# A change to a kernel

A Trainium2 kernel in raw Bass for eight cores. Each change is traced through the code before it is run; then its result is given, and at the end why.

## The inputs

From the reference program:

~~~python
kernel_name = 'mk_sandwich_d2_jaxref_1024_3e81e3'
~~~

The reference program's inputs, by name, type and shape, before any split over the cores:

~~~text
L0_attn_x: float32 [8, 4096, 1024]
L0_attn_gamma: float32 [1024]
L0_attn_w_qkv: float32 [3072, 1024]
L0_attn_w_out: float32 [1024, 1024]
L0_ffn_rhs: float32 [1024, 1024]
L1_attn_gamma: float32 [1024]
L1_attn_w_qkv: float32 [3072, 1024]
L1_attn_w_out: float32 [1024, 1024]
L1_ffn_qweights: int32 [6, 1024, 1024]
L1_ffn_scales: float32 [6, 1024, 64]
L1_ffn_biases: float32 [6, 1024]
L1_ffn_lora_a: float32 [6, 32, 1024]
L1_ffn_lora_b: float32 [6, 1024, 32]
L1_ffn_ln_gamma: float32 [3, 1024]
L1_ffn_ln_beta: float32 [3, 1024]
~~~

## The kernel

This version passes the check below. Parts that the changes do not touch are left out, as marked.

~~~python
import numpy as np
import ml_dtypes
import concourse.bass as bass
import concourse.mybir as mybir
from concourse.bass_utils import run_bass_kernel_spmd
F32 = mybir.dt.float32
BF16 = mybir.dt.bfloat16
I32 = mybir.dt.int32
AF = mybir.ActivationFunctionType
ALU = mybir.AluOpType
AX = mybir.AxisListType
BF = ml_dtypes.bfloat16
SEQ = 4096
D = 1024
NT = SEQ // 128
# ... lines 16 to 18 left out
NF = D // 128
SCALE_ATTN = float(DH) ** -0.5
C1 = float(np.sqrt(128.0))
MAGIC = 12582912.0
# ... lines 23 to 25 left out
class Prog:
# ... lines 27 to 55 left out
        self.dc = 0
# ... lines 57 to 62 left out
    def c(self, name):
        return self.counts.get(name, 0)
    def add(self, eng, fn, waits=(), inc=None, dma=False, chain=True):
        amt = 16 if dma else 1
        incs = inc if isinstance(inc, (list, tuple)) else ([inc] if inc else [])
        out = []
        for s in incs:
            self.sem(s)
            self.counts[s] += amt
            out.append((s, amt))
        ws = [(s, v) for (s, v) in waits if s is not None and v > 0]
        for s, _ in ws:
            self.sem(s)
        self.steps.append((eng, fn, ws, out[:1], dma, chain))
        for extra in out[1:]:
            self.steps.append((eng, _nop, [], [extra], False, True))
        return self.counts[incs[0]] if incs else 0
    def barrier(self):
        ws = [(s, self.c(s)) for s in self.counts if self.c(s) > 0]
        for eng in self.ENGINES:
            self.add(eng, _nop, waits=ws)
    def emit(self):
        steps = self.steps
        with self.nc.Block() as block:
            for eng_name in self.ENGINES:
                def mk(name):
                    def f(eng):
                        hw = {}
                        own = {}
                        for (e, fn, waits, incs, dma, chain) in steps:
# ... lines 93 to 100 left out
                            for (s, v) in waits:
# ... lines 102 to 116 left out
class Mem:
    def __init__(self, nc):
# ... lines 119 to 130 left out
        self.epscol = A("epscol", [128, 1], F32)
        self.eps11 = A("eps11", [1, 1], F32)
        self.cols = A("cols", [128, 16], F32)
# ... lines 134 to 174 left out
        self.qT = A("qT", [128, 8, 512], BF16, alias="xnT", sub=8192)
# ... lines 176 to 188 left out
        self.ps2 = [nc.alloc_psum_tensor(f"pp{i}", [128, 1024], F32) for i in range(4)]
        self.pf = [self.ps2[i // 2][:, i % 2 * 512:(i % 2 + 1) * 512] for i in range(6)]
        self.pb32 = [self.ps2[3][:, i * 512:(i + 1) * 512] for i in range(2)]
        self.pb = [b.bitcast(BF16).rearrange("p (a b) -> p a b", b=128) for b in self.pb32]
    def _at(self, name, shape, dtype, alias=None, sub=0):
        esize = {F32: 4, BF16: 2, I32: 4}[dtype]
        nbytes = int(np.prod(shape[1:])) * esize
# ... lines 196 to 203 left out
def col(M, i):
    return M.cols[:, i:i + 1]
def col2(M, i):
    return M.cols2[:, i:i + 1]
def emit_consts(p, M, io):
    nc = p.nc
    idb = nc.inline_tensor(np.eye(128, dtype=BF), "identb_c")
    p.add("sync", lambda e: e.dma_start(out=M.ident_bf[:], in_=idb.ap()),
          inc="dc", dma=True)
    p.add("vector", lambda e: e.memset(M.ones_col[:], 1.0), inc="vc")
    p.add("vector", lambda e: e.memset(M.onesK1[:], 1.0), inc="vc")
    p.add("vector", lambda e: e.memset(M.ones128[:], 1.0), inc="vc")
    p.add("vector", lambda e: e.memset(M.epscol[:], 1e-5), inc="vc")
    p.add("vector", lambda e: e.memset(M.eps11[:], 1e-5), inc="vc")
    for key, dst in (("gcols", M.gcol), ("lgcols", M.lgcol), ("lbcols", M.lbcol),
                     ("bcols", M.bcol)):
        if key in io:
            p.add("sync", lambda e, ap=io[key], dst=dst: e.dma_start(out=dst[:], in_=ap),
                  inc="dc", dma=True)
    p.dc = p.c("dc")
    p.vc = p.c("vc")
def engine_queues(p):
    def PE(fn, *waits, inc=False):
        p.add("tensor", fn, waits=[w for w in waits if w], inc="mm" if inc else None)
        return ("mm", p.c("mm"))
    def DV(fn, *waits):
        return ("ve", p.add("vector", fn, waits=[w for w in waits if w], inc="ve"))
    def AC(fn, *waits):
        return ("ae", p.add("scalar", fn, waits=[w for w in waits if w], inc="ae", chain=False))
    def GP(fn, *waits):
        return ("ge", p.add("gpsimd", fn, waits=[w for w in waits if w], inc="ge"))
    def DMA(out, in_, sem, *waits):
        v = p.add("sync", lambda e: e.dma_start(out=out, in_=in_),
                  waits=[w for w in waits if w], inc=sem, dma=True, chain=False)
        return (sem, v)
    return PE, DV, AC, GP, DMA
def rsqrt_eps(DV, var, y, vh, t, *waits):
    DV(lambda e: e.tensor_scalar(vh, var, 1e-5, -0.5, ALU.add, ALU.mult), *waits)
    DV(lambda e: e.tensor_scalar(y.bitcast(I32), vh.bitcast(I32), -0.5, 519526879.0,
                                 ALU.mult, ALU.add))
    for _ in range(3):
# ... lines 245 to 250 stand in the diff
        self.end = nc.sbuf_top
        self.at = {}
        def put(name, shape, dt, at=None):
            nonlocal off
            size = int(np.prod(shape[1:])) * {F32: 4, BF16: 2, I32: 4}[dt]
            o = off if at is None else at
            t = nc.alloc_sbuf_tensor_at("s_" + name, shape, dt, offset=o)
            if at is None:
                off += (size + 31) & ~31
            assert o + size <= self.end, (name, o + size, self.end)
            self.at[name] = o
            return t, o
        self.kT, okT = put("kT", [128, 8, 4096], BF16)
        self.v, ov = put("v", [128, 32, 1024], BF16)
        self.bst, _ = put("bst", [128, 2, 2, 6], F32)
        self.mv, _ = put("mv", [128, 2, 2], F32)
        self.r8, _ = put("r8", [128, 4], F32)
        self.y8, _ = put("y8", [128, 4], F32)
        self.t8, _ = put("t8", [128, 4], F32)
        self.cf, _ = put("cf", [128, 2, 2], F32)
        self.kmax, _ = put("kmax", [128, 8, 8], F32)
        self.qmax, _ = put("qmax", [128, 8, 8], F32)
# ... lines 273 to 278 stand in the diff
        self.xnT, oxn = put("xnT", [128, 2, 8, 512], BF16)
# ... lines 280 to 286 stand in the diff
        self.wo = self.wq
        self.wost = [put(f"wost{i}", [128, 1024], F32, at=(owk if i < 4 else owv) + i % 4 * 4096)[0]
                     for i in range(8)]
# ... lines 290 to 300 stand in the diff
    PE, DV, AC, GP, DMA = engine_queues(p)
    def rsqrt(v, y, t, n):
        v, y, t = v[:, 0:n], y[:, 0:n], t[:, 0:n]
        DV(lambda e: e.tensor_scalar(t.bitcast(I32), v.bitcast(I32), 1, None,
                                     ALU.logical_shift_right))
        DV(lambda e: e.tensor_scalar(y.bitcast(I32), t.bitcast(I32), -1.0, 1597463007.0,
                                     ALU.mult, ALU.add))
        for _ in range(3):
            DV(lambda e: e.tensor_mul(t, y, y))
            DV(lambda e: e.tensor_mul(t, t, v))
            DV(lambda e: e.tensor_scalar(t, t, -0.5, 1.5, ALU.mult, ALU.add))
            tok = DV(lambda e: e.tensor_mul(y, y, t))
        return tok
    pf = [t[:] for t in M.pf]
    DV(lambda e: e.memset(S.sel[:, 0, :], 1.0 / 32.0))
    sel_ok = DV(lambda e: e.memset(S.sel[:, 1, :], 1.0 / 128.0))
    gq_ok = DV(lambda e: e.tensor_scalar(S.gq[:], gc, SCALE_ATTN, None, ALU.mult), ("dc", p.dc))
    x_free = [None, None, None]
    x_in = {}
    def load_x(t):
        b = t % 3
        x_in[t] = DMA(S.x[:, b, :], x_src[t * 128:(t + 1) * 128, :], f"sx{b}", x_free[b])
# ... lines 323 to 326 left out
    def prep_stats(t0):
        for i in (0, 1):
            xs = S.x[:, (t0 + i) % 3, :]
            for hf in (0, 1):
                DV(lambda e, xs=xs, i=i, hf=hf: e.bn_stats(
                    S.bst[:, i, hf, :], xs[:, hf * 512:(hf + 1) * 512]), x_in[t0 + i])
            DV(lambda e, i=i: e.bn_aggr(S.mv[:, i, :], S.bst[:, i, :, :]))
        r8, y8, cf = S.r8, S.y8, S.cf
        DV(lambda e: e.tensor_scalar(r8[:, 0:2], S.mv[:, :, 1], 1e-5, None, ALU.add))
        DV(lambda e: e.tensor_copy(r8[:, 2:4], S.mv[:, :, 1]))
# ... lines 337 to 339 left out
        DV(lambda e: e.tensor_scalar(r8[:, 2:4], r8[:, 2:4], 32.0, 1e-12, ALU.mult, ALU.max))
        DV(lambda e: e.reciprocal(r8[:, 0:2], r8[:, 2:4]))
        DV(lambda e: e.tensor_mul(r8[:, 0:2], r8[:, 0:2], y8[:, 0:2]))
        DV(lambda e: e.tensor_scalar(cf[:, :, 1], r8[:, 0:2], 32.0, None, ALU.mult))
        for i in (0, 1):
            t, b = t0 + i, (t0 + i) % 3
            tok = DV(lambda e, i=i, b=b: e.tensor_scalar(
                S.prep[:, i, :], S.x[:, b, :], S.mv[:, i, 0:1], cf[:, i, 1:2],
                ALU.subtract, ALU.mult), prep_free[i])
            x_free[b] = tok
            applied[t] = tok
            if t + 3 < NT:
                load_x(t + 3)
    xn_ready = {}
    def transposes(t):
        C, i, s = t // 4, t % 2, (t // 4) % 2
        for j in range(NF):
            tok = PE(lambda e, j=j, i=i: e.transpose(
                M.pb[i][:, j, :], S.prep[:, i, j * 128:(j + 1) * 128], M.ident_bf[:]),
                *((applied[t], pb_free[i], ("dc", p.dc)) if j == 0 else ()), inc=(j == NF - 1))
        prep_free[i] = tok
        ev = DV(lambda e, t=t, i=i, s=s: e.tensor_copy(
            S.xnT[:, s, :, (t % 4) * 128:(t % 4 + 1) * 128], M.pb[i][:]), tok, xnT_free[s])
# ... lines 363 to 367 left out
    def load_w(m, off, tiles, *waits):
        for fi in tiles:
            w_in[m, fi] = DMA(stage(m, fi)[:], wqkvT[fi * 128:(fi + 1) * 128, off:off + D],
                              f"sw{m}{fi}", *waits)
    def cast_w(m, wb, g, engines):
        toks = {}
        for fi in range(NF):
            src, eng = stage(m, fi), engines[fi % len(engines)]
            if eng == "v":
                toks["v"] = DV(lambda e, fi=fi, src=src: e.tensor_scalar(
                    wb[:, fi, :], src[:], g[:, fi:fi + 1], None, ALU.mult), w_in[m, fi], gq_ok)
# ... lines 379 to 412 left out
    for C in range(NQ):
        s = C % 2
        xr = xn_ready.get(C)
        xn = made[C] if made else S.xnT[:, s]
        sq_tok = {}
        qe = None
        def norm(i):
            nonlocal nn
            b = nn % 2
            mv = PE(lambda e, i=i, b=b: e.matmul(pf[4 + b], M.ones128[:], S.sq[:, i % 4, :],
# ... lines 423 to 485 left out
    A_mm = tok
    sq_done = sq_tok[15]
    for C in range(1, NQ):
        DV(lambda e, C=C: e.tensor_max(S.kmax[:, :, C], S.kmax[:, :, C], S.kmax[:, :, C - 1]))
# ... lines 490 to 493 left out
    q_free = [A_mm, A_mm]
# ... lines 495 to 500 left out
    for fi in range(NF):
        for hf in (0, 1):
# ... lines 503 to 505 left out
        wo_ok = DV(lambda e, fi=fi: e.tensor_scalar(
# ... lines 507 to 511 left out
    st = {"rs": nrm_free[0], "misc": nrm_free[1]}
# ... lines 513 to 536 left out
    def emit_exp(i):
        qt, h, pr = steps[i]
        b, w, sl = i % 2, width(qt, pr), i % 4
        tok = AC(lambda e, b=b, w=w, sl=sl, h=h, qt=qt: e.activation(
            S.probs[:, sl, 0:w], PS[b][:, 0:w], AF.Exp, bias=S.negM[:, h, qt:qt + 1], scale=1.0),
            s_tok[i], negM_ok, probs_free[sl])
        s_free[b] = (tok,)
        if pr >= 2 * qt:
            step = 512 if pr == 2 * qt else 256
            view = S.probs[:, sl, 0:2 * step].rearrange("p (a b) -> p a b", b=step)[:, :, 0:128]
            tok = GP(lambda e, view=view: e.affine_select(
                view, view, [[0, 2], [1, 128]], ALU.is_ge, 0.0, base=0, channel_multiplier=-1), tok)
        return tok
    def emit_AV(i, ready):
# ... lines 551 to 553 left out
        for k, (kc, q0, c0) in enumerate(pieces(qt, pr)):
            first, last = (pr == 0 and k == 0), (pr == n - 1 and k == 1)
            tok = PE(lambda e, kc=kc, q0=q0, c0=c0, sl=sl, h=h, po=po, first=first, last=last: e.matmul(
                po[:, q0:512], S.v[:, kc, h * 128:(h + 1) * 128], S.probs[:, sl, c0:c0 + 512 - q0],
                start=first, stop=last, skip_group_check=True),
                *((ready, v_last, po_free[h % 2]) if k == 0 else ()), inc=last)
        return tok
    def emit_RS(i, toks):
        qt, h, pr = steps[i]
        for k, (kc, q0, c0) in enumerate(pieces(qt, pr - 1) + pieces(qt, pr)):
            sl = (i - 1 + k // 2) % 4
            if qt == 0:
                out, ones = RS[:, q0:512], M.ones128[:]
                first = k == 0
            else:
                out, ones = RS[32 * k:32 * k + 32, q0:512], M.ones128[:, 0:32]
                first = pr == 1
            tok = PE(lambda e, out=out, ones=ones, sl=sl, c0=c0, q0=q0, first=first, pr=pr, qt=qt: e.matmul(
                out, ones, S.probs[:, sl, c0:c0 + 512 - q0], start=first,
                stop=(pr == 2 * qt + 1), skip_group_check=True),
                *((st["rs"], *toks) if k == 0 else ()), inc=(k == 3))
        probs_free[(i - 1) % 4] = probs_free[i % 4] = tok
        return tok
    def head_end(qt, h, av, rs):
        k = h % 2
        hi, lo = S.hi[:, k, :], S.lo[:, k, :]
        DV(lambda e: e.tensor_copy(hi, RS), rs, hl_free[k], wo_ok)
        d = DV(lambda e: e.tensor_sub(lo, RS, hi))
        st["rs"] = d
        def later():
            w = S.sel[:, 1 if qt == 0 else 0, :]
            PE(lambda e: e.matmul(MISC, w, hi, start=True, stop=False, skip_group_check=True),
               d, st["misc"], sel_ok)
            t = PE(lambda e: e.matmul(MISC, w, lo, start=False, stop=True, skip_group_check=True),
                   inc=True)
            hl_free[k] = t
            r = DV(lambda e: e.reciprocal(S.rcp[:, k, :], MISC), t)
            st["misc"] = r
# ... lines 592 to 594 left out
            st["feat", qt] = f
        return later
    xb_in, xb_free = {}, [A_mm, A_mm, A_mm]
    x_free_A = list(x_free)
    def load_xb(t):
        b = t % 3
        xb_in[t] = DMA(S.x[:, b, :], x_src[t * 128:(t + 1) * 128, :], f"sx{b}", xb_free[b], x_free_A[b])
    for t in range(3):
        load_xb(t)
    def out_group(qt, n):
        tt, hf = n // 2, n % 2
        t, ys = qt * 4 + tt, tt % 2
        for fi in range(NF):
            tok = PE(lambda e, fi=fi, tt=tt, hf=hf: e.matmul(
                MISC, S.feat[:, qt % 2, fi, tt * 128:(tt + 1) * 128],
                S.wo[:, fi, hf * 512:(hf + 1) * 512], start=(fi == 0), stop=(fi == NF - 1),
                skip_group_check=True),
                *((st["feat", qt], st["misc"], wo_ok) if fi == 0 else ()), inc=(fi == NF - 1))
        feat_free[qt % 2] = tok
        DV(lambda e: e.bn_stats(S.bst[:, 0, hf, :], MISC), tok)
        st["misc"] = DV(lambda e: e.tensor_copy(S.y[:, ys, hf * 512:(hf + 1) * 512], MISC), y_free[ys])
        if hf == 1:
            DV(lambda e: e.bn_aggr(S.mv[:, 0, :], S.bst[:, 0, :, :]))
            DV(lambda e: e.tensor_scalar(S.r8[:, 0:1], S.mv[:, 0, 1:2], 1e-5, None, ALU.add))
            rsqrt(S.r8, S.y8, S.t8, 1)
            b = t % 3
            r = DV(lambda e: e.scalar_tensor_tensor(
                S.x[:, b, :], S.y[:, ys, :], S.y8[:, 0:1], S.x[:, b, :], ALU.mult, ALU.add), xb_in[t])
            y_free[ys] = r
            xb_free[b] = DMA(x_dst[t * 128:(t + 1) * 128, :], S.x[:, b, :], f"so{b}", r)
# ... lines 625 to 630 stand in the diff
    todo = []
    out_q = []
    for i in range(N):
        qt, h, pr = steps[i]
        ready[i] = emit_exp(i)
        if i + 2 < N:
            emit_S(i + 2)
        if pr == 0 and h == 0:
            if qt > 0 and qt + 1 < NQ:
                q_free[(qt + 1) % 2] = last_S[qt - 1]
                load_q(qt + 1)
        av = emit_AV(i, ready[i])
        if pr % 2 == 1:
            rs = emit_RS(i, [ready[i - 1], ready[i]])
        if pr == 2 * qt + 1:
            todo.append((i + 2, head_end(qt, h, av, rs)))
        while todo and todo[0][0] <= i:
# ... lines 648 to 653 stand in the diff
    for _, f in todo:
        f()
    for n in range(8):
        out_group(NQ - 1, n)
class MidMem:
    def __init__(self, nc, S):
# ... lines 660 to 667 stand in the diff
        small = k + 63488
        def col(name, shape, dt=F32):
            nonlocal small
            t = put(name, shape, dt, small)
            small += (int(np.prod(shape[1:])) * 4 + 31) & ~31
            assert small <= k + 65536
            return t
        self.bst, self.bs2 = col("bst", [128, 2, 6]), col("bs2", [128, 2, 6])
        self.mv, self.mv2 = col("mv", [128, 2, 2]), col("mv2", [128, 2, 2])
        self.amax, self.sd, self.rstd = [col(n, [128, 2]) for n in ("amax", "sd", "rstd")]
        self.ls, self.inv, self.eps = col("ls", [128, 2]), col("inv", [128, 2]), col("eps", [128, 3, 2])
        self.sum, self.ssq = col("sum", [128, 2, 2]), col("ssq", [128, 2])
        self.m1, self.v1, self.s1 = [col(n, [128, 2]) for n in ("m1", "v1", "s1")]
# ... lines 681 to 707 stand in the diff
    w_in = {}
    def load_w(n):
        m, fi = wlist[n]
        off = (D, 0, 2 * D)[m]
        w_in[n] = DMA(S.x[:, n % 3, :], wqkvT[fi * 128:(fi + 1) * 128, off:off + D], f"sx{n % 3}",
                      F["st"][n % 3])
    def cast_w(n):
        m, fi = wlist[n]
        wb, g = ((S.wk, gc), (S.wq, S.gq[:]), (S.wv, gc))[m]
        F["st"][n % 3] = GP(lambda e: e.tensor_scalar(
            wb[:, fi, :], S.x[:, n % 3, :], g[:, fi:fi + 1], 0.0, ALU.mult, ALU.add),
# ... lines 719 to 751 stand in the diff
            for hf in (0, 1):
                DV(lambda e, t=t, hf=hf: e.bn_stats(Z.bst[:, hf, :], X(t)[:, hf * 512:hf * 512 + 512]),
# ... lines 754 to 769 stand in the diff
        DV(lambda e: e.reciprocal(Z.ls[:], Z.ls[:]))
        DV(lambda e: e.scalar_tensor_tensor(Z.inv[:], Z.ls[:], -1.0, Z.rstd[:], ALU.mult, ALU.mult))
        rdy["p2"] = DV(lambda e: e.scalar_tensor_tensor(Z.eps[:, n % 3, :], Z.ls[:], 1e-5, Z.ls[:],
                                                        ALU.mult, ALU.mult))
# ... lines 774 to 815 stand in the diff
            a = rdy["z"] = AC(lambda e, i=i: e.activation(
                Z.y[:, i, :], Z.y[:, i, :], AF.Identity, bias=Z.nb1[:, i:i + 1],
# ... lines 818 to 825 stand in the diff
                DV(lambda e, t=t, hf=hf: e.bn_stats(Z.bs2[:, hf, :], X(t)[:, hf * 512:hf * 512 + 512]),
# ... lines 827 to 834 stand in the diff
        DV(lambda e: e.scalar_tensor_tensor(Z.cf[:], Z.l2[:], 32.0, Z.sve[:], ALU.mult, ALU.mult),
           rdy.get("xn"))
        d = rdy["l1"] = DV(lambda e: e.scalar_tensor_tensor(Z.nb[:], Z.mv2[:, :, 0], -1.0, Z.cf[:],
# ... lines 838 to 889 stand in the diff
                nw += 1
    return Z.xn
class FfnMem:
    def __init__(self, nc, base):
        off = (base + 31) & ~31
        end = nc.sbuf_top
        def put(name, shape, dt, at=None):
            nonlocal off
            size = int(np.prod(shape[1:])) * {F32: 4, BF16: 2, I32: 4}[dt]
            o = off if at is None else at
            t = nc.alloc_sbuf_tensor_at("f_" + name, shape, dt, offset=o)
            if at is None:
                off += (size + 31) & ~31
            assert o + size <= end, (name, o + size, end)
            return t, o
# ... lines 905 to 908 left out
        self.bb = [put(f"bb{i}", [128, 1024], F32, at=yg[2 + i // 2][1] + i % 2 * 4096)[0]
                   for i in range(3)]
        self.xp, _ = put("xp", [128, 2, 1024], F32)
        self.prep, _ = put("prep", [128, 2, 1024], BF16)
        self.r, _ = put("r", [128, 2, 512], F32)
        self.u, _ = put("u", [128, 2, 512], BF16)
        self.sq, _ = put("sq", [128, 5, 512], BF16)
        self.qi, oqi = put("qi", [128, 2, 1024], I32)
        self.qf, _ = put("qf", [128, 2, 1024], F32, at=oqi)
        self.yf, _ = put("yf", [128, 2, 1024], F32, at=oqi)
        self.sc, osc = put("sc", [128, 2, 1024], F32)
        self.h.append(put("h5", [128, 8, 512], BF16, at=osc)[0])
        self.la, ola = put("la", [32, 2, 1024], BF16)
        self.lb, _ = put("lb", [32, 2, 1024], BF16)
        self.xf, _ = put("xf", [128, 2, 1024], F32, at=ola)
        self.laf, olf = put("laf", [32, 1024], F32)
        self.b5f, _ = put("b5f", [64, 1024], F32, at=olf)
        self.b5, _ = put("b5", [64, 1024], BF16)
        self.s32, _ = put("s32", [64, 128], BF16)
        self.bst, _ = put("bst", [128, 2, 6], F32)
        self.bsp, _ = put("bsp", [128, 2, 6], F32)
        self.mv, _ = put("mv", [128, 2], F32)
        self.cf, _ = put("cf", [128, 2, 4], F32)
        self.rr, _ = put("rr", [128, 2, 4], F32)
        self.ws, _ = put("ws", [128, 2], F32)
        self.bc, _ = put("bc", [128, 3, 8], F32)
        self.neg1, _ = put("neg1", [128, 1], F32)
def emit_f1(p, M, F, io):
    qwT, scT, laN, lbT = io["qwT"], io["scT"], io["laN"], io["lbT"]
    brow, x_src, x_dst = io["brow"], io["x_src"], io["x_dst"]
    PE, DV, AC, GP, DMA = engine_queues(p)
    pf = M.pf
    ident = M.ident_bf[:]
    LORA, ST, TR = M.ps2[2], M.pb32[1], M.pb[0]
    S = {"h_free": [None] * 6, "prep_free": [None] * 2, "xp_free": [None] * 2, "tr_free": None,
         "q_free": [None] * 2, "s_free": [None] * 2, "l_free": [None] * 2, "lora_free": None,
# ... lines 945 to 951 left out
    def load_xp(t):
        b = t % 2
        xp_in[t] = DMA(F.xp[:, b, :], x_src[t * 128:(t + 1) * 128, :], f"fx{b}", S["xp_free"][b])
    def pro_stats(t):
        b = t % 2
        xs, cf = F.xp[:, b, :], F.cf[:, b, :]
        for hf in (0, 1):
            DV(lambda e, hf=hf: e.bn_stats(F.bsp[:, hf, :], xs[:, hf * 512:(hf + 1) * 512]),
               xp_in[t])
        DV(lambda e: e.bn_aggr(F.mv[:], F.bsp[:]))
        rsqrt_eps(DV, F.mv[:, 1:2], cf[:, 0:1], cf[:, 2:3], cf[:, 3:4], S["prep_free"][b])
        d = DV(lambda e: e.scalar_tensor_tensor(cf[:, 1:2], F.mv[:, 0:1], -1.0, cf[:, 0:1],
                                                ALU.mult, ALU.mult))
        prepped[t] = S["xp_free"][b] = AC(lambda e: e.activation(
            F.prep[:, b, :], xs, AF.Identity, bias=cf[:, 1:2], scale=cf[:, 0:1]), d)
        if t + 2 < NT:
            load_xp(t + 2)
    def pro_transpose(t):
        g, b = t // 4, t % 2
        for j in range(NF):
            tok = PE(lambda e, j=j: e.transpose(TR[:, j, :], F.prep[:, b, j * 128:(j + 1) * 128],
                                                ident),
                     *((prepped[t], S["tr_free"], ("dc", p.dc)) if j == 0 else ()),
                     inc=(j == NF - 1))
        S["prep_free"][b] = tok
        hb = h_buf[g]
        free = S["h_free"][hb] if g > 5 else (S["s_free"][0] if g == 5 else None)
# ... lines 979 to 993 left out
    def prep_w(i, j):
# ... lines 995 to 997 left out
        a = AC(lambda e: e.activation(qf, F.qi[:, s, :], AF.Identity, bias=F.neg1[:],
                                      scale=1.0 / 7.5), d1, neg1_ok)
        g = S["s_free"][s] = GP(lambda e: e.tensor_mul(qf, qf, F.sc[:, s, :]), a, d2)
        for hf in (0, 1):
# ... lines 1002 to 1037 left out
    def Y1(g, blk, hook):
        i, hb, yb = 2 * blk, h_buf[g], g % 4
        sqt = []
        for oc in range(NF):
            b = bank()
            for j in range(NF):
                tok = PE(lambda e, j=j, oc=oc, b=b: e.matmul(
# ... lines 1045 to 1047 left out
                    inc=(j == NF - 1))
# ... lines 1049 to 1060 left out
        rs = F.r[:, k, :]
# ... lines 1062 to 1067 left out
        def act(ocs):
            for oc in ocs:
# ... lines 1070 to 1073 left out
                g_ready[g] = S["u_free"][n] = AC(lambda e, oc=oc, n=n: e.activation(
                    F.yg[yb][:, oc, :], F.u[:, n, :], AF.Gelu, bias=M.lbcol[:, blk, oc:oc + 1],
                    scale=M.lgcol[:, blk, oc:oc + 1]), d, ("dc", p.dc))
# ... lines 1077 to 1079 left out
    def Y2(g, blk, hook):
        i, hb, yb = 2 * blk + 1, h_buf[g], g % 4
        for oc in range(NF):
            b = bank()
            for j in range(NF):
                tok = PE(lambda e, j=j, oc=oc, b=b: e.matmul(
# ... lines 1086 to 1088 left out
                    inc=(j == NF - 1))
# ... lines 1090 to 1099 left out
    def Y2_last(g, hook):
        hb, yb = h_buf[g], g % 4
        def tile(tt):
            t, k = g * 4 + tt, tt % 2
            cols = slice(tt * 128, (tt + 1) * 128)
# ... lines 1105 to 1123 left out
            rr = F.rr[:, k, :]
# ... lines 1125 to 1128 left out
            for hf, b in enumerate(bs):
                a = S["m_free"][b] = AC(lambda e, b=b, hf=hf: e.activation(
                    F.yf[:, k, hf * 512:(hf + 1) * 512], pf[b], AF.Identity, bias=rr[:, 1:2],
                    scale=rr[:, 0:1]), d, S["yf_free"][k], S["q_free"][0], S["q_free"][1])
# ... lines 1133 to 1150 left out
    first = [(f, t) for t in range(16) for f in (pro_stats, pro_transpose)]
# ... lines 1152 to 1158 left out
    for i in range(3):
        DV(lambda e, i=i: e.reduce_sum(F.ws[:, 0:1], F.bb[i][:], axis=AX.X), bb_in[i])
        DV(lambda e: e.tensor_scalar(F.ws[:, 1:2], F.ws[:, 0:1], 1.0 / D, None, ALU.mult))
        bc_ok = DV(lambda e, i=i: e.tensor_scalar(F.bc[:, i, :], M.bcol[:, 2 * i, :], F.ws[:, 1:2],
                                                  None, ALU.subtract), ("dc", p.dc))
    def pro(t):
        return [lambda: pro_stats(t), lambda: pro_transpose(t)]
    plan = {u: {oc: [] for oc in range(NF)} for u in range(48)}
    for n, (f, t) in enumerate(first):
        plan[n // 8][n % 8].append(lambda f=f, t=t: f(t))
    for n in range(40):
        plan[n // 2][(2, 7)[n % 2]].append(lambda: next(ws_))
# ... lines 1171 to 1183 left out
    def b5_prep():
        nonlocal b5_ok
        d = DMA(F.b5f[:], brow[5:6, :].broadcast_to([64, D]), "fla", S["laf_free"])
# ... lines 1187 to 1193 left out
    for batch in range(2):
        gs = [batch * 4 + k for k in range(4)]
        for blk in range(3):
            for kind in (1, 2):
                for g in gs:
# ... lines 1199 to 1203 left out
                    if kind == 1:
# ... lines 1205 to 1211 left out
def _new_prog():
# ... lines 1213 to 1215 left out
    M = Mem(nc)
    return nc, p, M
def _finish(p):
    p.add("sync", _nop, waits=[(s, p.c(s)) for s in ("do0", "do1")])
    p.emit()
def build_fused_program():
    nc, p, M = _new_prog()
    S = AttnMem(nc, M._offsets["sqjunk"])
    x = nc.dram_tensor("x", [SEQ, D], F32, kind="ExternalInput").ap()
    out = nc.dram_tensor("out", [SEQ, D], F32, kind="ExternalOutput").ap()
    xbuf = nc.dram_tensor("xbuf", [SEQ, D], F32, kind="Internal").ap()
    wqkvT0 = nc.dram_tensor("wqkvT0", [D, 3 * D], F32, kind="ExternalInput").ap()
    woutT0 = nc.dram_tensor("woutT0", [D, D], F32, kind="ExternalInput").ap()
    wqkvT1 = nc.dram_tensor("wqkvT1", [D, 3 * D], F32, kind="ExternalInput").ap()
    woutT1 = nc.dram_tensor("woutT1", [D, D], F32, kind="ExternalInput").ap()
    gcols = nc.dram_tensor("gcols", [128, 2, 8], F32, kind="ExternalInput").ap()
    rhsT = nc.dram_tensor("rhsT", [D, D], F32, kind="ExternalInput").ap()
    qwT = nc.dram_tensor("qwT", [6, D, D], I32, kind="ExternalInput").ap()
    scT = nc.dram_tensor("scT", [6, 64, D], F32, kind="ExternalInput").ap()
    laN = nc.dram_tensor("laN", [6, 32, D], F32, kind="ExternalInput").ap()
    brow = nc.dram_tensor("brow", [6, D], F32, kind="ExternalInput").ap()
    lbT = nc.dram_tensor("lbT", [6, 32, D], F32, kind="ExternalInput").ap()
# ... lines 1238 to 1252 stand in the diff
    emit_attn(p, M, S, io, 1, made)
    p.barrier()
    io = dict(base, x_src=xbuf, x_dst=out, qwT=qwT, scT=scT, laN=laN, lbT=lbT, brow=brow)
    emit_f1(p, M, FfnMem(nc, M._offsets["sqjunk"]), io)
    _finish(p)
    return nc
def _layout_weights(inputs):
    ct = np.ascontiguousarray
    d = {}
    d["wqkvT0"] = ct(inputs["L0_attn_w_qkv"].T)
    d["woutT0"] = ct(inputs["L0_attn_w_out"].T)
    d["wqkvT1"] = ct(inputs["L1_attn_w_qkv"].T)
    d["woutT1"] = ct(inputs["L1_attn_w_out"].T)
# ... lines 1266 to 1271 stand in the diff
    d["laN"] = ct(inputs["L1_ffn_lora_a"])
    d["brow"] = ct(inputs["L1_ffn_biases"])
    d["lbT"] = ct(inputs["L1_ffn_lora_b"].transpose(0, 2, 1))
    d["lgcols"] = ct(inputs["L1_ffn_ln_gamma"].reshape(3, 8, 128).transpose(2, 0, 1))
    d["lbcols"] = ct(inputs["L1_ffn_ln_beta"].reshape(3, 8, 128).transpose(2, 0, 1))
    d["bcols"] = ct(inputs["L1_ffn_biases"].reshape(6, 8, 128).transpose(2, 0, 1))
    return d
def kernel(**inputs):
    ins = {k: np.asarray(v) for k, v in inputs.items()}
    w = _layout_weights(ins)
    xs = [np.ascontiguousarray(ins["L0_attn_x"][b]) for b in range(8)]
    cores = list(range(8))
    nc = build_fused_program()
    in_maps = [dict(w, x=xs[b]) for b in range(8)]
    res = run_bass_kernel_spmd(nc, in_maps, core_ids=cores)
    return np.stack([res.results[b]["out"] for b in range(8)], axis=0)
~~~

## The check

Each version is built for the chip and then run in the instruction-level simulator with its race detector on. The run must end, and the outputs must be finite and agree with the reference within bounds. A version can fail by a data race, a semaphore race, a deadlock, NaN or inf, wrong values, a read of memory that it has not written, or a refusal by the build. The simulator fills memory that was never written with NaN and refuses most reads of bytes that still belong to an earlier tile.

## Change 1, to the kernel above

~~~diff
--- before.py
+++ after.py
@@ -245,6 +245,32 @@
         DV(lambda e: e.scalar_tensor_tensor(t, y, y, vh, ALU.mult, ALU.mult))
         tok = DV(lambda e: e.tensor_scalar(y, t, 1.5, y, ALU.add, ALU.mult))
     return tok
+def quantise_rhs(p, S, io, free):
+    rhsT, rhs, rrow, rq = io["rhsT"], io["rhs"], io["rrow"], io["rq"]
+    PE, DV, AC, GP, DMA = engine_queues(p)
+    rb_free = None
+    for o in range(NF):
+        d = DMA(S.rb[:], rhsT[o * 128:(o + 1) * 128, :], "rb", rb_free, *free)
+        yield
+        rb_free = DV(lambda e, o=o: e.tensor_reduce(S.rmx[:, o:o + 1], S.rb[:], AX.X, ALU.max,
+                                                    apply_absolute_value=True), d)
+    DV(lambda e: e.tensor_scalar(S.rsc[:], S.rmx[:], 1e-12, 1.0 / 127.0, ALU.max, ALU.mult))
+    d = DV(lambda e: e.reciprocal(S.rin[:], S.rsc[:]))
+    for k, c in ((0, S.rsc), (1, S.rin)):
+        st = ("rr", p.add("sync", lambda e, k=k, c=c: e.dma_start(
+            out=rrow[k].rearrange("(o p) -> p o", p=128), in_=c[:], allow_slow_non_contiguous=True),
+            waits=[d], inc="rr", dma=True, chain=False))
+    yield
+    ri_in = DMA(S.ri[:], rrow[1:2, :].broadcast_to([128, D]), "ri", st, *free)
+    q_free = [None, None]
+    for j in range(NF):
+        d = DMA(S.rb[:], rhs[j * 128:(j + 1) * 128, :], "rb", rb_free)
+        yield
+        g = GP(lambda e: e.tensor_mul(S.rb[:], S.rb[:], S.ri[:]), d, ri_in)
+        yield
+        r = rb_free = DV(lambda e, j=j: e.tensor_scalar(
+            S.rq[:, j % 2, :], S.rb[:], MAGIC, -MAGIC, ALU.add, ALU.add), g, q_free[j % 2], *free)
+        q_free[j % 2] = DMA(rq[j], S.rq[:, j % 2, :], f"rq{j % 2}", r)
 class AttnMem:
     def __init__(self, nc, base):
         off = (base + 31) & ~31
@@ -273,6 +299,9 @@
         self.negM, _ = put("negM", [128, 8, 8], F32)
         self.gq, _ = put("gq", [128, 8], F32)
         self.sel, _ = put("sel", [128, 2, 128], BF16)
+        self.rmx, _ = put("rmx", [128, 8], F32)
+        self.rsc, _ = put("rsc", [128, 8], F32)
+        self.rin, _ = put("rin", [128, 8], F32)
         self.wk, owk = put("wk", [128, 8, 1024], BF16)
         self.wq, owq = put("wq", [128, 8, 1024], BF16)
         self.wv, owv = put("wv", [128, 8, 1024], BF16)
@@ -280,7 +309,7 @@
         self.qst, oq = put("qst", [128, 8, 512], BF16)
         self.x, ox = put("x", [128, 3, 1024], F32)
         self.prep, opr = put("prep", [128, 2, 1024], BF16)
-        self.sq, _ = put("sq", [128, 4, 512], BF16)
+        self.sq, osq = put("sq", [128, 4, 512], BF16)
         self.wst = [put(f"wst{i}", [128, 1024], F32,
                         at=ov + 61440 - 4096 * i if i < 12 else okT + (i - 12) * 8192 + 4096)[0]
                     for i in range(20)]
@@ -290,11 +319,14 @@
         self.q, _ = put("q", [128, 2, 8, 512], BF16, at=oxn)
         self.feat, _ = put("feat", [128, 2, 8, 512], BF16, at=owk)
         self.probs, _ = put("probs", [128, 4, 1024], BF16, at=oq)
+        self.rb, _ = put("rb", [128, 1024], F32, at=owv + 8192)
+        self.ri, _ = put("ri", [128, 1024], F32, at=owv + 12288)
+        self.rq, _ = put("rq", [128, 2, 1024], BF16, at=osq)
         self.y, _ = put("y", [128, 2, 1024], F32, at=opr)
         self.rcp, _ = put("rcp", [128, 2, 512], F32, at=owv)
         self.hi, _ = put("hi", [128, 2, 512], BF16, at=owv + 4096)
         self.lo, _ = put("lo", [128, 2, 512], BF16, at=owv + 6144)
-def emit_attn(p, M, S, io, layer, made=None):
+def emit_attn(p, M, S, io, layer, made=None, side=None):
     x_src, x_dst = io["x_src"], io["x_dst"]
     wqkvT, woutT, qspill = io["wqkvT"], io["woutT"], io["qspill"]
     gc = M.gcol[:, layer, :]
@@ -625,6 +657,7 @@
             if t + 3 < NT:
                 load_xb(t + 3)
     N = len(steps)
+    more = side(p, S, io, (A_mm, wo_ok)) if side else iter(())
     emit_S(0)
     emit_S(1)
     ready = {}
@@ -648,6 +681,8 @@
             todo.pop(0)[1]()
             if h == 0 and qt > 0 and ("feat", qt - 1) in st and not out_q and pr <= 2:
                 out_q = [(qt - 1, n) for n in range(8)]
+        if i > 150 and i % 8 == 4:
+            next(more, None)
         per = max(1, (2 * qt + 2) * H // 10)
         if out_q and (i % per == 0):
             out_group(*out_q.pop(0))
@@ -660,8 +695,8 @@
         def put(name, shape, dt, at):
             return nc.alloc_sbuf_tensor_at("m_" + name, shape, dt, offset=at)
         k = S.at["kT"]
-        self.x = put("x", [128, 8, 1024], F32, k)
-        self.d = put("d", [128, 4, 1024], F32, k + 32768)
+        self.x = put("x", [128, 10, 1024], F32, k)
+        self.d = put("d", [128, 2, 1024], F32, k + 40960)
         self.y = put("y", [128, 2, 1024], F32, k + 49152)
         self.rs = put("rs", [128, 1024], F32, k + 57344)
         self.junk = put("junk", [128, 1024], BF16, k + 61440)
@@ -681,27 +716,27 @@
         self.r1, self.nb1 = col("r1", [128, 2]), col("nb1", [128, 2])
         self.sv, self.sve, self.l2 = [col(n, [128, 2]) for n in ("sv", "sve", "l2")]
         self.cf, self.nb = col("cf", [128, 2]), col("nb", [128, 2])
-        self.rmx, self.rsc, self.rin = [col(n, [128, 8]) for n in ("rmx", "rsc", "rin")]
         self.q = put("q", [128, 4, 1024], BF16, S.at["v"])
         self.xn = [put(f"xn{C}", [128, 8, 512], BF16,
                        S.at["v"] + (C + 1) * 8192 if C < 7 else S.at["xnT"]) for C in range(NQ)]
         self.w = put("w", [128, 8, 1024], BF16, S.at["xnT"] + 8192)
         self.qT = put("qT", [128, 2, 8, 128], BF16, S.at["sq"])
 def emit_mid(p, M, S, Z, io):
-    x_src, x_dst, rhsT, wqkvT, rowrt = (io[k] for k in ("x_src", "x_dst", "rhsT", "wqkvT", "rowrt"))
+    x_src, x_dst, wqkvT = io["x_src"], io["x_dst"], io["wqkvT"]
     PE, DV, AC, GP, DMA = engine_queues(p)
     ident = M.ident_bf[:]
-    TRQ, TRX = M.pb[0], M.pb[1]
+    TRQ = M.pb
+    TRX = [b.bitcast(BF16).rearrange("p (a b) -> p a b", b=128) for b in M.pf[4:6]]
     NB = NT // 2
-    F = {"x": [None] * 8, "xs": [None] * 8, "d": [None] * 4, "q": [None] * 4, "y": [None] * 2,
-         "qT": [None] * 2, "trq": None, "trx": None, "ps": [None] * 3, "prep": [None] * 2,
-         "st": [None] * 3, "np": 0}
+    F = {"x": [None] * 10, "xs": [None] * 10, "d": [None] * 2, "q": [None] * 4, "y": [None] * 2,
+         "qT": [None] * 2, "trq": [None] * 2, "trx": [None] * 2, "ps": [None] * 2,
+         "prep": [None] * 2, "st": [None] * 3}
     x_in, d_tok, q_tok, qT_tok, y_tok, x2_tok, xn_tok, rdy = {}, {}, {}, {}, {}, {}, {}, {}
     def X(t):
-        return Z.x[:, t % 8, :]
+        return Z.x[:, t % 10, :]
     def load_x(t):
-        x_in[t] = DMA(X(t), x_src[t * 128:(t + 1) * 128, :], f"mx{t % 8}", F["x"][t % 8],
-                      F["xs"][t % 8])
+        x_in[t] = DMA(X(t), x_src[t * 128:(t + 1) * 128, :], f"mx{t % 10}", F["x"][t % 10],
+                      F["xs"][t % 10])
     gc = M.gcol[:, 1, :]
     gq_ok = DV(lambda e: e.tensor_scalar(S.gq[:], gc, SCALE_ATTN, None, ALU.mult), ("dc", p.dc))
     wlist = [(m, fi) for m in range(3) for fi in range(NF)]
@@ -719,33 +754,6 @@
             w_in[n], gq_ok)
         if n + 3 < 24:
             load_w(n + 3)
-    def rhs_tile(o):
-        b, s = 4 + o % 4, o % 4
-        xt, qs = Z.x[:, b, :], Z.q[:, s, :]
-        rin = DMA(xt, rhsT[o * 128:(o + 1) * 128, :], f"mx{b}", F["x"][b])
-        def first():
-            DV(lambda e: e.tensor_reduce(Z.rmx[:, o:o + 1], xt, AX.X, ALU.max,
-                                         apply_absolute_value=True), rin)
-            DV(lambda e: e.tensor_scalar(Z.rsc[:, o:o + 1], Z.rmx[:, o:o + 1], 1e-12, 1.0 / 127.0,
-                                         ALU.max, ALU.mult))
-            DV(lambda e: e.reciprocal(Z.rin[:, o:o + 1], Z.rsc[:, o:o + 1]))
-            r = DV(lambda e: e.tensor_scalar(xt, xt, Z.rin[:, o:o + 1], MAGIC, ALU.mult, ALU.add))
-            F["x"][b] = a = AC(lambda e: e.activation(qs, xt, AF.Copy, bias=-MAGIC), r, F["q"][s])
-            tr = (TRQ, TRX)[o % 2]
-            key = ("trq", "trx")[o % 2]
-            for j in range(NF):
-                t = PE(lambda e, j=j: e.transpose(tr[:, j, :], qs[:, j * 128:(j + 1) * 128], ident),
-                       *((a, F[key], ("dc", p.dc)) if j == 0 else ()), inc=(j == NF - 1))
-            F["q"][s] = t
-            F[key] = AC(lambda e: e.activation(Z.w[:, :, o * 128:(o + 1) * 128], tr, AF.Copy), t)
-            rdy["w"] = F[key]
-        return first
-    def rhs_rows():
-        st = ("mr", p.add("sync", lambda e: e.dma_start(
-            out=rowrt[0:8, 0:128].rearrange("o p -> p o"), in_=Z.rsc[:],
-            allow_slow_non_contiguous=True), waits=[("ve", p.c("ve"))], inc="mr", dma=True, chain=False))
-        rdy["rs"] = DMA(Z.rs[:].rearrange("p (o c) -> p o c", c=128),
-                        rowrt[0:8, 0:128].unsqueeze(0).broadcast_to([128, 8, 128]), "mr", st)
     def P1(n):
         for i in (0, 1):
             t = 2 * n + i
@@ -754,16 +762,17 @@
                    x_in[t])
             a = DV(lambda e, i=i: e.bn_aggr(Z.mv[:, i, :], Z.bst[:]), rdy.get("d1"))
             d_tok[t] = AC(lambda e, t=t, i=i: e.activation(
-                Z.d[:, t % 4, :], X(t), AF.Identity, bias=Z.mv[:, i, 0:1], scale=-1.0),
-                a, F["d"][t % 4])
+                Z.d[:, t % 2, :], X(t), AF.Identity, bias=Z.mv[:, i, 0:1], scale=-1.0),
+                a, F["d"][t % 2])
         rdy["sd"] = AC(lambda e: e.activation(Z.sd[:], Z.mv[:, :, 1], AF.Sqrt, bias=M.epscol[:]),
                        a, rdy.get("p2"), ("vc", p.vc))
         rdy["d1"] = rdy["sd"]
     def P2(n):
         for i in (0, 1):
             t = 2 * n + i
-            DV(lambda e, t=t, i=i: e.tensor_reduce(Z.amax[:, i:i + 1], Z.d[:, t % 4, :], AX.X, ALU.max,
+            DV(lambda e, t=t, i=i: e.tensor_reduce(Z.amax[:, i:i + 1], Z.d[:, t % 2, :], AX.X, ALU.max,
                                                    apply_absolute_value=True), d_tok[t])
+    def P3(n):
         DV(lambda e: e.reciprocal(Z.rstd[:], Z.sd[:]), rdy["sd"])
         DV(lambda e: e.tensor_mul(Z.ls[:], Z.amax[:], Z.rstd[:]))
         DV(lambda e: e.tensor_scalar(Z.ls[:], Z.ls[:], 1e-12, 1.0 / 127.0, ALU.max, ALU.mult))
@@ -774,42 +783,45 @@
         for i in (0, 1):
             t = 2 * n + i
             r = DV(lambda e, t=t, i=i: e.tensor_scalar(
-                Z.d[:, t % 4, :], Z.d[:, t % 4, :], Z.inv[:, i:i + 1], MAGIC, ALU.mult, ALU.add))
-            q_tok[t] = F["d"][t % 4] = AC(lambda e, t=t: e.activation(
-                Z.q[:, t % 4, :], Z.d[:, t % 4, :], AF.Copy, bias=-MAGIC), r, F["q"][t % 4])
+                Z.d[:, t % 2, :], Z.d[:, t % 2, :], Z.inv[:, i:i + 1], MAGIC, ALU.mult, ALU.add))
+            q_tok[t] = F["d"][t % 2] = AC(lambda e, t=t: e.activation(
+                Z.q[:, t % 4, :], Z.d[:, t % 2, :], AF.Copy, bias=-MAGIC), r, F["q"][t % 4])
     def Q(t):
+        i = t % 2
         for j in range(NF):
-            tok = PE(lambda e, j=j: e.transpose(TRQ[:, j, :], Z.q[:, t % 4, j * 128:(j + 1) * 128],
+            tok = PE(lambda e, j=j: e.transpose(TRQ[i][:, j, :], Z.q[:, t % 4, j * 128:(j + 1) * 128],
                                                 ident),
-                     *((q_tok[t], F["trq"], ("dc", p.dc)) if j == 0 else ()), inc=(j == NF - 1))
+                     *((q_tok[t], F["trq"][i], ("dc", p.dc)) if j == 0 else ()), inc=(j == NF - 1))
         F["q"][t % 4] = tok
-        qT_tok[t] = F["trq"] = DV(lambda e: e.tensor_copy(Z.qT[:, t % 2, :, :], TRQ), tok,
-                                  F["qT"][t % 2])
+        qT_tok[t] = F["trq"][i] = DV(lambda e: e.tensor_copy(Z.qT[:, i, :, :], TRQ[i]), tok,
+                                     F["qT"][i])
+    g_tok = {}
     def G(t):
-        b = F["np"] % 3
-        F["np"] += 1
-        ps, i = M.ps2[b], t % 2
+        i = t % 2
         for hf in (0, 1):
             for j in range(NF):
                 tok = PE(lambda e, j=j, hf=hf: e.matmul(
-                    ps[:, hf * 512:(hf + 1) * 512], Z.qT[:, i, j, :],
+                    M.ps2[i][:, hf * 512:(hf + 1) * 512], Z.qT[:, i, j, :],
                     Z.w[:, j, hf * 512:(hf + 1) * 512], start=(j == 0), stop=(j == NF - 1)),
-                    *((qT_tok[t], rdy["w"], F["ps"][b]) if j == 0 else ()), inc=(j == NF - 1))
-        F["qT"][i] = tok
-        y = F["ps"][b] = DV(lambda e: e.scalar_tensor_tensor(
-            Z.y[:, i, :], ps[:], 1.0, Z.rs[:], ALU.mult, ALU.mult, accum_out=Z.sum[:, 0, i:i + 1]),
-            tok, rdy["rs"], F["y"][i], rdy.get("e1"))
-        y_tok[t] = AC(lambda e: e.activation(Z.junk[:], Z.y[:, i, :], AF.Square,
-                                             accum_out=Z.ssq[:, i:i + 1]), y, rdy.get("e1"), rdy.get("jk"))
-        rdy["jk"] = y_tok[t]
-    def E(n):
+                    *((qT_tok[t], w_ok, F["ps"][i]) if j == 0 else ()), inc=(j == NF - 1))
+        F["qT"][i] = g_tok[t] = tok
+    def Y(t):
+        i = t % 2
+        y = F["ps"][i] = DV(lambda e: e.scalar_tensor_tensor(
+            Z.y[:, i, :], M.ps2[i][:], 1.0, Z.rs[:], ALU.mult, ALU.mult,
+            accum_out=Z.sum[:, 0, i:i + 1]), g_tok[t], rs_ok, F["y"][i])
+        y_tok[t] = rdy["jk"] = AC(lambda e: e.activation(
+            Z.junk[:], Z.y[:, i, :], AF.Square, accum_out=Z.ssq[:, i:i + 1]), y, rdy.get("e1"),
+            rdy.get("jk"))
+    def E1(n):
         DV(lambda e: e.tensor_scalar(Z.m1[:], Z.sum[:, 0, :], 1.0 / D, None, ALU.mult))
         DV(lambda e: e.tensor_mul(Z.v1[:], Z.m1[:], Z.m1[:]))
         DV(lambda e: e.scalar_tensor_tensor(Z.v1[:], Z.ssq[:], 1.0 / D, Z.v1[:], ALU.mult,
                                             ALU.subtract), y_tok[2 * n + 1])
         d = rdy["e1"] = DV(lambda e: e.tensor_add(Z.v1[:], Z.v1[:], Z.eps[:, n % 3, :]))
-        a = AC(lambda e: e.activation(Z.s1[:], Z.v1[:], AF.Sqrt), d)
-        DV(lambda e: e.reciprocal(Z.r1[:], Z.s1[:]), a, rdy.get("z"))
+        rdy["s1"] = AC(lambda e: e.activation(Z.s1[:], Z.v1[:], AF.Sqrt), d)
+    def E2(n):
+        DV(lambda e: e.reciprocal(Z.r1[:], Z.s1[:]), rdy["s1"], rdy.get("z"))
         d = DV(lambda e: e.scalar_tensor_tensor(Z.nb1[:], Z.m1[:], -1.0, Z.r1[:], ALU.mult, ALU.mult))
         for i in (0, 1):
             t = 2 * n + i
@@ -818,8 +830,8 @@
                 scale=Z.r1[:, i:i + 1]), d)
             x2_tok[t] = F["y"][i] = GP(lambda e, t=t, i=i: e.tensor_add(X(t), X(t), Z.y[:, i, :]),
                                        a, d_tok[t])
-            F["xs"][t % 8] = DMA(x_dst[t * 128:(t + 1) * 128, :], X(t), f"mo{t % 8}", x2_tok[t])
-    def L(n):
+            F["xs"][t % 10] = DMA(x_dst[t * 128:(t + 1) * 128, :], X(t), f"mo{t % 10}", x2_tok[t])
+    def L1(n):
         for i in (0, 1):
             t = 2 * n + i
             for hf in (0, 1):
@@ -827,8 +839,9 @@
                    x2_tok[t])
             d = DV(lambda e, i=i: e.bn_aggr(Z.mv2[:, i, :], Z.bs2[:]), rdy.get("sv"))
         AC(lambda e: e.activation(Z.sv[:], Z.mv2[:, :, 1], AF.Sqrt), d, rdy.get("l1"))
-        a = rdy["sv"] = AC(lambda e: e.activation(Z.sve[:], Z.mv2[:, :, 1], AF.Sqrt, bias=M.epscol[:]))
-        DV(lambda e: e.reciprocal(Z.sve[:], Z.sve[:]), a)
+        rdy["sv"] = AC(lambda e: e.activation(Z.sve[:], Z.mv2[:, :, 1], AF.Sqrt, bias=M.epscol[:]))
+    def L2(n):
+        DV(lambda e: e.reciprocal(Z.sve[:], Z.sve[:]), rdy["sv"])
         DV(lambda e: e.tensor_mul(Z.l2[:], Z.sv[:], Z.sve[:]))
         rdy["l1"] = DV(lambda e: e.tensor_scalar(Z.l2[:], Z.l2[:], 32.0, 1e-12, ALU.mult, ALU.max))
         DV(lambda e: e.reciprocal(Z.l2[:], Z.l2[:]))
@@ -838,52 +851,56 @@
                                                             ALU.mult, ALU.mult))
         for i in (0, 1):
             t = 2 * n + i
-            xn_tok[t] = F["x"][t % 8] = rdy["xn"] = AC(lambda e, t=t, i=i: e.activation(
+            xn_tok[t] = F["x"][t % 10] = rdy["xn"] = AC(lambda e, t=t, i=i: e.activation(
                 S.prep[:, i, :], X(t), AF.Identity, bias=Z.nb[:, i:i + 1], scale=Z.cf[:, i:i + 1]),
                 d, F["prep"][i])
-            if t + 8 < NT:
-                load_x(t + 8)
+            if t + 10 < NT:
+                load_x(t + 10)
     def T(t):
+        i = t % 2
         for j in range(NF):
-            tok = PE(lambda e, j=j: e.transpose(TRX[:, j, :], S.prep[:, t % 2, j * 128:(j + 1) * 128],
+            tok = PE(lambda e, j=j: e.transpose(TRX[i][:, j, :], S.prep[:, i, j * 128:(j + 1) * 128],
                                                 ident),
-                     *((xn_tok[t], F["trx"], ("dc", p.dc)) if j == 0 else ()), inc=(j == NF - 1))
-        F["prep"][t % 2] = tok
-        F["trx"] = AC(lambda e: e.activation(
-            Z.xn[t // 4][:, :, t % 4 * 128:(t % 4 + 1) * 128], TRX, AF.Copy), tok)
+                     *((xn_tok[t], F["trx"][i], ("dc", p.dc)) if j == 0 else ()), inc=(j == NF - 1))
+        F["prep"][i] = tok
+        F["trx"][i] = AC(lambda e: e.activation(
+            Z.xn[t // 4][:, :, t % 4 * 128:(t % 4 + 1) * 128], TRX[i], AF.Copy), tok)
     for t in range(4):
         load_x(t)
-    todo = [rhs_tile(o) for o in range(4)]
-    P1(0)
-    for o in range(4):
-        todo[o]()
-    todo = [rhs_tile(o) for o in range(4, 8)]
+    w_ok = DMA(Z.w[:], io["rq"].rearrange("j p o -> p j o"), "mw")
+    rs_ok = DMA(Z.rs[:], io["rrow"][0:1, :].broadcast_to([128, D]), "mr")
+    for t in range(4, 10):
+        load_x(t)
     for n in range(3):
         load_w(n)
-    for o in range(4):
-        todo[o]()
-    P2(0)
-    rhs_rows()
-    for t in range(4, 8):
-        load_x(t)
     nw = 0
-    for n in range(1, NB + 3):
+    for n in range(NB + 3):
+        e, g, l = n - 2, n - 1, n - 3
+        if 0 <= e < NB:
+            E1(e)
         if n < NB:
             P1(n)
-        if 0 <= n - 1 < NB:
-            Q(2 * n - 2)
-            Q(2 * n - 1)
-            G(2 * n - 2)
-        if 0 <= n - 2 < NB:
-            L(n - 2)
+        if 0 <= e < NB:
+            E2(e)
+        if 0 <= g < NB:
+            Q(2 * g)
+            Q(2 * g + 1)
+            G(2 * g)
+            G(2 * g + 1)
+        if 0 <= l < NB:
+            L1(l)
         if n < NB:
             P2(n)
-        if 0 <= n - 1 < NB:
-            G(2 * n - 1)
-            E(n - 1)
-        if 0 <= n - 2 < NB:
-            T(2 * n - 4)
-            T(2 * n - 3)
+        if 0 <= l < NB:
+            L2(l)
+        if n < NB:
+            P3(n)
+        if 0 <= g < NB:
+            Y(2 * g)
+            Y(2 * g + 1)
+        if 0 <= l < NB:
+            T(2 * l)
+            T(2 * l + 1)
         for _ in range(2):
             if nw < 24:
                 cast_w(nw)
@@ -1238,15 +1255,17 @@
     lgcols = nc.dram_tensor("lgcols", [128, 3, 8], F32, kind="ExternalInput").ap()
     lbcols = nc.dram_tensor("lbcols", [128, 3, 8], F32, kind="ExternalInput").ap()
     bcols = nc.dram_tensor("bcols", [128, 6, 8], F32, kind="ExternalInput").ap()
-    rowrt = nc.dram_tensor("rowrt", [8, 512], F32, kind="Internal").ap()
+    rrow = nc.dram_tensor("rrow", [2, D], F32, kind="Internal").ap()
+    rq = nc.dram_tensor("rq", [8, 128, D], BF16, kind="Internal").ap()
+    rhs = nc.dram_tensor("rhs", [D, D], F32, kind="ExternalInput").ap()
     qspill = nc.dram_tensor("qspill", [NQ, 128, H, 512], BF16, kind="Internal").ap()
     base = {"gcols": gcols, "lgcols": lgcols, "lbcols": lbcols, "bcols": bcols,
-            "rowrt": rowrt, "qspill": qspill}
+            "rrow": rrow, "rq": rq, "qspill": qspill}
     emit_consts(p, M, base)
-    io = dict(base, x_src=x, x_dst=xbuf, wqkvT=wqkvT0, woutT=woutT0)
-    emit_attn(p, M, S, io, 0)
+    io = dict(base, x_src=x, x_dst=xbuf, wqkvT=wqkvT0, woutT=woutT0, rhsT=rhsT, rhs=rhs)
+    emit_attn(p, M, S, io, 0, side=quantise_rhs)
     p.barrier()
-    io = dict(base, x_src=xbuf, x_dst=xbuf, rhsT=rhsT, wqkvT=wqkvT1)
+    io = dict(base, x_src=xbuf, x_dst=xbuf, wqkvT=wqkvT1)
     made = emit_mid(p, M, S, MidMem(nc, S), io)
     p.barrier()
     io = dict(base, x_src=xbuf, x_dst=xbuf, wqkvT=wqkvT1, woutT=woutT1)
@@ -1266,6 +1285,7 @@
     g0 = ct(inputs["L0_attn_gamma"].reshape(8, 128).T)
     g1 = ct(inputs["L1_attn_gamma"].reshape(8, 128).T)
     d["gcols"] = ct(np.stack([g0, g1], axis=1))
+    d["rhs"] = ct(inputs["L0_ffn_rhs"])
     d["rhsT"] = ct(inputs["L0_ffn_rhs"].T)
     d["qwT"] = ct(inputs["L1_ffn_qweights"].transpose(0, 2, 1))
     d["scT"] = ct(inputs["L1_ffn_scales"].transpose(0, 2, 1))
~~~

### Trace

1. Hunks in order.
 - `quantise_rhs`: a generator using `S.rb`, `S.ri`, `S.rq`, `S.rmx/rsc/rin`, DRAM `rrow` and `rq`, and semaphores `rb`, `rr`, `ri`, `rq0`, `rq1`.
 - AttnMem: three 32-byte columns; `osq` is kept; `rb` at `owv + 8192`, `ri` at `owv + 12288`, `rq` at `osq`.
 - emit_attn: `side`, and `next(more, None)` when `i > 150 and i % 8 == 4`.
 - MidMem: `x` 10 slots, `d` 2 slots at k+40960; its three `r*` columns are gone.
 - emit_mid: TRQ over two banks, TRX over pf[4:6], `ps` over ps2[0..1]; `rhs_tile`/`rhs_rows` removed; P2, E and L split; new loop order; `w_ok` and `rs_ok` loads.
 - Program: `rrow`, `rq`, `rhs` tensors, `side=quantise_rhs`, `d["rhs"]`.

2. Is the generator finished before the barrier? N = 8·(2+4+…+16) = 576. Calls fall at i = 156, 164, …, 572, which is 53. The yields are 8 + 1 + 16 = 25, so 26 calls suffice. The barrier then waits on the full counts of `rq0`, `rq1` and `rr`, so mid's read of DRAM `rq` is ordered.

3. Are the values right? `c[p,o]` goes to `rrow[k]` at o·128+p, the output column index. `S.ri` broadcasts row 1, and `rb` holds rows of `rhs` with the input index on partitions. `rq[j]` is [128, D], and `"j p o -> p j o"` gives `Z.w[p, j, o]`, which is what G multiplies. The add of MAGIC and then -MAGIC is done in fp32 and leaves integers of at most 127, exact in bf16.

4. Semaphore `rr`: two DMAs may be in flight, and the only in-phase wait is for 32, the sum of both. An intermediate value cannot meet it. `rb` has one DMA at a time, since each waits for `rb_free`, which follows the previous one.

5. `rb` hazards: the DMA writes, GP multiplies in place waiting for `d, ri_in`, DV reads waiting for `g`, and the next DMA waits for `rb_free`. All are closed. `tensor_mul` on GpSimd has only SBUF operands, which is legal.

6. Placement of `rb` and `ri`: wv is 8·1024·2 = 16384 bytes. `rcp` takes owv+0..4096, `hi` 4096..6144, `lo` 6144..8192, `rb` 8192..12288, `ri` 12288..16384. The earlier tenants `wost4..7` are read by the DV casts that end in `wo_ok`, and `free` contains `wo_ok`. These are disjoint from live buffers.

7. Placement of `rq`: [128,2,1024] BF16 is 4096 bytes at `osq`. Who else owns those bytes during attention? `prep` is [128,2,1024] BF16, 4096 bytes at opr, and `sq` is put directly after it, so osq = opr + 4096. The line `self.y, _ = put("y", [128, 2, 1024], F32, at=opr)` takes 2·1024·4 = 8192 bytes, opr..opr+8192. Hence `S.y[:, 1, :]` is exactly the 4096 bytes of `S.rq`: slot 0 is y[:,1,0:512] and slot 1 is y[:,1,512:1024].

8. Do the two live at the same time? Calls 1–8 each issue one `rhsT` load, call 9 issues the `rr` DMAs, call 10 loads `rhs` j=0, call 11 does GP, and call 12 does the DV write of rq j=0 and its DMA. Call c is at i = 156 + 8(c−1), so the rq write for j is at i = 244 + 16j: 244, 260, 276, 292, 308, 324, 340, 356.

9. Tile qt starts at i = 8·qt·(qt+1): qt=5 at 240, qt=6 at 336. The head_end of i=239 is popped at i=241 with pr=1, h=0, so `out_q` is filled for tile 4. per = 12·8//10 = 9. Groups run at i = 243 (n=0), 252, 261 (n=2), 270 (n=3), 279, 288, 297 (n=6), 306 (n=7). Groups n=2,3,6,7 have ys = 1.

10. Can an rq write fall between a y[1] write and its last read? y[1] lives from 261 to 270 and from 297 to 306. The rq writes at 260, 276, 292, 308 miss both windows, and DV is one queue. In tile 5's groups (per = 11: 341, 352, 363 for n=2, 374 for n=3), 340 and 356 miss as well. So y itself is not corrupted.

11. Can a y[1] write overtake the DMA that reads `rq`? At i=244 `q_free[0] = DMA(rq[0], S.rq[:, 0, :], "rq0", r)` is issued. At i=261 DV runs `tensor_copy(S.y[:, ys, hf * 512:...], MISC)` with wait `y_free[ys]`, plus `tok` on the preceding bn_stats. `y_free[1]` is an older DV stt, and `tok` is the MISC matmul. Neither includes `rq0`. The first wait for it is `q_free[0]` at j=2, i=276, which is later.

12. Does a transitive path close it? The DV write at i=260 waits for GP, which waits for the `rb` load of j=1, issued after the rq0 DMA on the same sync queue. The Trainium skill's DMA page says that completion is not FIFO per issuing engine and that only the completion semaphore gives order. The semaphore `rb` says nothing about `rq0`. The same holds for slot 1: its DMA is issued at 260, y[:,1,512:] is written at 270, and `rq1` is first waited at 292. It recurs for the j=2 DMA (276) against 297, j=3 (292) against 306, and j=6 (340) against 363.

13. Remaining mid places. Sizes: x 40960, d to 49152, y to 57344, all flush. PSUM: ps2[0], ps2[1] are banks 0–3, TRX banks 4–5, TRQ banks 6–7, each with its own free token. `eps[n % 3]` is written in P3 at n and read by E1 at n+2. `sum` is read by E1 before Y of the same trip. `d` is freed by `q_tok` before the next P1. X slots reload only after `xn_tok` and the store. The AttnMem growth is 96 bytes; the base offset is in left-out lines, so the total cannot be formed.

14. Weighing: every wait names an earlier step, so no deadlock is expected. The arithmetic holds. The finding is the aliasing of `S.rq` with `S.y[:, 1, :]`: a DMA read of `rq` and a later vector write to the same SBUF bytes with no semaphore between them. It is in the instruction streams on every schedule, so the race detector should report it before any value comparison. Even if timing leaves the values intact, the forecast is a data race.

Verdict before the run: it fails with a data race (chance of passing: 4 in 100).

### Result

The version failed with a data race.

~~~text
RaceCondition: Single-core race (core 0)
WRITE(s_y_166) without proper synchronization with prior op READ(s_rq_165) that updates rq1 to 16, but this WRITE only waited on rq1 >= 0. The prior op is SDMA packets on HWDGE queue of SP (qSPDynamicHW) engines 0,1,2,3,4,5,6,7,8,9,10,11,12,13,14,15 (#135 on engine 0).
Prior Instruction I-404 :  SP DMACopy wait:S[ve]>=1289 out=[dt.bfloat16@rq_set+131072:[[1024, 128], [1, 1024]]] in=[dt.bfloat16@s_rq_165_set+1024:[[2048, 128], [1, 1024]]] queue=qSPDynamicHW mode=Copy oob_is_err=True cce_op=AluOpType.bypass single_packet=False ant_dge_precooked=True  update:S[rq1]+=16
Current Instruction I-2688 : DVE TensorCopy wait:S[ve]>=1296 out=[dt.float32@s_y_166_set+1536:[[2048, 128], [1, 512]]] in=[dt.float32@pp2_set+512:[[1024, 128], [1, 512]]]  update:S[ve]++1
~~~

## Trying a fix

Steps 7, 11 and 12 found this: I-404 reads `rq` slot 1 (offset 1024), raising `rq1` to 16; I-2688 overwrites it at `s_y` offset 1536, group n=3, waiting only on `ve`. The copy must await `rq{hf}`; its neighbour n=2 needs `rq0`. Printed placements show no spare bytes.

~~~diff
--- before.py
+++ after.py
@@ -645,5 +645,6 @@
         feat_free[qt % 2] = tok
         DV(lambda e: e.bn_stats(S.bst[:, 0, hf, :], MISC), tok)
-        st["misc"] = DV(lambda e: e.tensor_copy(S.y[:, ys, hf * 512:(hf + 1) * 512], MISC), y_free[ys])
+        st["misc"] = DV(lambda e: e.tensor_copy(S.y[:, ys, hf * 512:(hf + 1) * 512], MISC), y_free[ys],
+                        (f"rq{hf}", p.c(f"rq{hf}")))
         if hf == 1:
             DV(lambda e: e.bn_aggr(S.mv[:, 0, :], S.bst[:, 0, :, :]))
~~~

`hf` names exactly the aliased slot, and `p.c` gives the count of stores issued so far; `add` drops a zero. Later stores of that slot follow vector writes queued behind the wait, so the semaphore stays ordered. Every wait names an earlier step, so no deadlock follows. The rq writes still miss the y[1] windows of step 10. The remaining risk is a fault in the rewritten mid phase that this race hid. Chance of passing: 84 in 100.

The patched version passed the check.

The run confirms that the wait cures the reported race; the patched version was not run on a chip. It also adds order that nothing needs. The `hf` = 0 wait is not needed, so "its neighbour n=2 needs `rq0`" is false: the wait for the j=1 `rb` load already orders that read. `hf` names the aliased slot only where `ys` is 1; groups with `ys` = 0 write other bytes and wait all the same. By the code, a wait on `rq1` only where `ys` and `hf` are 1 would do; that form was not run.

## Why change 1 failed

The deciding rule comes from the Trainium skill's DMA page: a DMA's completion semaphore is the order an author has. A later load on the same rings that has been waited for also orders an earlier DMA's read. Before the change, `S.y[:, 1, :]` lay only over `sq`, last used in the first phase, so no DMA read those bytes in this one. A chip has the same unordered read and overwrite. The gap in time may often hide it; not run.

The trace in hindsight. The forecast was right. Step 7, the overlap of `S.rq` with `S.y[:, 1, :]`, decided it.

Step 12 is false: "The semaphore `rb` says nothing about `rq0`". Both transfers span 128 partitions and use the same 16 engines on one queue. Within one ring a later packet's write comes after an earlier packet's read. The j=1 load is waited for by GP at i=252, and the vector write at i=260 waits for GP, so the y write at 261 is ordered.

"It recurs for the j=2 DMA (276) against 297" and "j=6 (340) against 363" fall likewise, closed at 292 and 356. Open are j=1 against 270, j=3 against 306, and the unlisted j=7 (356) against 374 and against 418 (n=7). All four are in slot 1, and the patched version waits on `rq1` before each.

To carry over. When a change places a buffer that a `sync` DMA reads over an old one with `at=`, compute the byte ranges of every tensor that overlaps it, a larger one that starts at a neighbouring offset included, and find for each later write by an engine the wait, direct or through a later DMA on the same queue and engines, that covers the DMA's read.
